# A change to a kernel

A Trainium2 kernel in raw Bass. Each change is traced through the code before it is run; then its result is given, and at the end why.

## The inputs

From the reference program:

~~~python
kernel_name = 'mk_gnn_preln_d2_gnn_r8_0fe3b5'
~~~

The reference program's inputs, by name, type and shape:

~~~text
x: float32 [6250, 64]
src: int32 [200000]
dst: int32 [200000]
edge_attr_64: float32 [200000, 64]
edge_weight: float32 [200000]
L0_gnn_W: float32 [64, 64]
L0_gnn_b: float32 [64]
L1_gnn_W_msg: float32 [128, 64]
L1_gnn_b_msg: float32 [64]
L1_gnn_W_upd: float32 [64, 64]
L1_gnn_b_upd: float32 [64]
L1_gnn_eps: float32 [1]
~~~

## The kernel

This version passes the check below. Parts that the changes do not touch are left out, as marked.

~~~python
import concourse.bass as bass
from concourse import mybir
from contextlib import ExitStack
def two_layer_gnn(
    nc: bass.Bass,
    x: bass.AP,
    src: bass.AP,
    dst: bass.AP,
    edge_attr: bass.AP,
    edge_weight: bass.AP,
    W0: bass.AP,
    b0: bass.AP,
    W_msg: bass.AP,
    b_msg: bass.AP,
    W_upd: bass.AP,
    b_upd: bass.AP,
    eps: bass.AP,
    out: bass.AP,
):
    fp32 = mybir.dt.float32
    i32 = mybir.dt.int32
    u16 = mybir.dt.uint16
# ... lines 23 to 26 left out
    ALU = mybir.AluOpType
    ACT = mybir.ActivationFunctionType
    AX = mybir.AxisListType
    N, D = x.shape
    E = src.shape[0]
    P = 128
    NB = -(-N // P)
    FULL = N // P
    TAIL = N - FULL * P
    KB = 7
    UNITS = NB // KB
    assert UNITS * KB == NB and FULL == NB - 1 and TAIL > 0
    KD = KB * D
    J = 8
    G = P * J
    SLOTS = 4
    NG = -(-E // G)
    NG = -(-NG // SLOTS) * SLOTS
    BODIES = NG // SLOTS
    LAST = NG - 1
    assert (NG - 1) * G < E <= NG * G
    TWICE = NG * G - E
    assert TWICE % J == 0
    WIN = 72
    MAXW = -(-N // WIN)
    DA = D + 1
    HALF = (P, NG - P)
    ROWS2 = (HALF[1] - 1) // 16 * 16
    LN_EPS = 1e-5
    DEG_EPS = 1e-6
    JA = 4
    JH = J - JA
    WT = 10
    KH = 2
    KW = -(-NB // KH)
    WP = 1
    TILES = SLOTS * JA
    COLS = TILES * WT
    RING = 8
    BANKS1 = 4
    GCOLS = JA * WT
    assert KH * KW * WT <= 512 and TILES % RING == 0 and KH * P <= 256 and RING == 2 * JA
    KA = KB
    NA = UNITS
    SPAN = KA * P
    PICKS = 2
    J0 = J - PICKS
    GATHERED = BODIES * JH
    BANKS = (3, 5)
    SPLIT = 2
    ROUND_STEPS = 10 + TILES
    h0_table = nc.dram_tensor("h0_table", (N, D), fp32, kind="Internal").ap()
    p1_table = nc.dram_tensor("p1_table", (N, D), fp32, kind="Internal").ap()
    keys = nc.dram_tensor("keys", (KB, NG, PICKS * P), i16, kind="Internal").ap()
    least = nc.dram_tensor("least", (JA, NG), fp32, kind="Internal").ap()
    QB = (KB + 1) // 2
    BANK = 512
    assert QB * P == BANK and KB * DA <= BANK
    CONSTS = 7
    ctx = ExitStack()
    with ctx:
        def sb(name, shape, dt=fp32):
            return ctx.enter_context(nc.sbuf_tensor(name, shape, dt))
        def sem(name):
            return ctx.enter_context(nc.semaphore(name))
# ... lines 92 to 97 left out
        W1b_sb = sb("W1b_sb", [P, P])
# ... lines 99 to 103 left out
        with nc.sbuf_tensor("adj", [P, KH * KW, COLS], fp32) as adj, \
                nc.sbuf_tensor("hot_p", [P, RING, KH * P], fp32) as hot_p, \
                nc.sbuf_tensor("hot_c", [P, RING, WP, KW * WT], fp32) as hot_c:
# ... lines 107 to 110 left out
        eT = sb("eT", [P, J // 2 * P])
# ... lines 112 to 167 left out
        deg = sb("deg", [P, 2, KB])
        sums_sb = sb("sums_sb", [P, N + WIN])
        idx = sb("idx", [P, SLOTS, J], i32)
        rows = sb("rows", [P, SLOTS, J, DA])
        ea = sb("ea", [P, SLOTS, J * D])
        src_f = ea[:, :, :].rearrange("p s d -> p (s d)").rearrange("p (h e) -> p h e", h=2)
        room = sb("room", [P, 4 * J * D])
        w_raw = room[:, :].rearrange("p (h e) -> p h e", h=2)
        pre = room[:, 0:2 * J * D].rearrange("p (i e) -> p i e", i=2)
        msg = room[:, 2 * J * D:].rearrange("p (i e) -> p i e", i=2)
        hT = room[:, 0:2 * BANK].rearrange("p (i q e) -> p i q e", i=2, q=QB)
        dw = sb("dw", [P, SLOTS, 2, J + 1])
        onehot = sb("onehot", [P, SLOTS * (JH + 1) * WIN])
        hots1 = [onehot[:, i * (JH + 1) * WIN:(i + 1) * (JH + 1) * WIN].rearrange("p (j w) -> p j w", w=WIN)
                 for i in range(SLOTS)]
        spare = h_sb[:, :, :].rearrange("p n d -> p (n d)")
        hots = [onehot[:, i * J * WIN:(i + 1) * J * WIN].rearrange("p (j w) -> p j w", j=J) for i in range(2)]
        hots += [spare[:, i * J * WIN:(i + 1) * J * WIN].rearrange("p (j w) -> p j w", j=J) for i in range(2)]
        msgs = [msg[:, 0, :], msg[:, 1, :]]
        msgs += [spare[:, 2 * J * WIN + i * J * D:2 * J * WIN + (i + 1) * J * D] for i in range(2)]
        wall = room[:, 0:SLOTS * (JH + 1) * DA].rearrange("p (s j f) -> p s j f", s=SLOTS, j=JH + 1)
        wrows = [wall[:, s, :, :] for s in range(SLOTS)]
        tick = sb("tick", [1, SLOTS])
        ps = ctx.enter_context(nc.psum_tensor("ps", [P, 8, 512], fp32))
        psW = [ps[:, 0, 0:WIN], ps[:, 7, 0:WIN]]
        psT = ps[:, 1, :]
        psM = ps[:, 2, :]
        psR = [ps[:, 3:5, :], ps[:, 5:7, :]]
        psU = [ps[:, 1 + i, 0:KB * DA] for i in range(2)]
        psN = [ps[:, 1 + i, 0:KD] for i in range(2)]
        psH = [ps[:, 5 + i, :].rearrange("p (q e) -> p q e", q=QB) for i in range(2)]
        psP = [ps[:, 7 * i, 0:KD] for i in range(2)]
        psS = ps[:, 7, :]
        psG = ps[:, 3, 0:192]
        psC = ps[0:1, 1, 0:2 * P]
        psA = [ps[:, 1 + i, 0:KH * KW * WT] for i in range(BANKS1)]
        psX = ps[:, 5, 0:COLS]
        psL = ps[:, 5, 0:KH * KW * WT]
        psY = ps[:, 6, 0:SLOTS * DA].rearrange("p (s f) -> p s f", f=DA)
        s_w = sem("weights_loaded")
        s_x = [sem(f"x_loaded{u}") for u in range(UNITS)]
        s_src = sem("src_loaded")
        s_dst = sem("dst_loaded")
        s_wt = sem("edge_weight_loaded")
        s_pad = sem("last_block_padded")
# ... lines 213 to 275 left out
        s_win = [sem("window0_summed"), sem("window1_summed")]
        s_acc = [sem("window0_added"), sem("window1_added")]
# ... lines 278 to 280 left out
        s_more_acc = [sem("more_window0_added"), sem("more_window1_added")]
# ... lines 282 to 294 left out
        def unit(t, u):
            return t[:, u * KB:(u + 1) * KB, :]
        def nodes(u):
            return sums_sb[0:D, u * KB * P:(u + 1) * KB * P].rearrange("f (n p) -> f n p", p=P)
        def block_nodes(n):
            return sums_sb[:, n * P:(n + 1) * P]
        @block.sync
        def _(sp):
# ... lines 303 to 309 left out
            def blocks(table, lo, hi):
                return table[lo * P:hi * P, :].rearrange("(n p) d -> p n d", p=P)
            def load_edges(to, a, loaded):
                sp.dma_start(to[:, 0, :], a[0:P * G].rearrange("(r e) -> r e", e=G)).then_inc(loaded, 16)
                sp.dma_start(to[0:ROWS2, 1, :],
                             a[P * G:(P + ROWS2) * G].rearrange("(r e) -> r e", e=G)).then_inc(loaded, 16)
                sp.dma_start(to[ROWS2:HALF[1] - 1, 1, :],
                             a[(P + ROWS2) * G:LAST * G].rearrange("(r e) -> r e", e=G)).then_inc(loaded, 16)
                sp.dma_start(to[HALF[1] - 1:HALF[1], 1, :],
                             a[E - G:E].rearrange("(r e) -> r e", e=G)).then_inc(loaded, 16)
            def load_x(u):
                if u < UNITS - 1:
                    sp.dma_start(unit(x_sb, u), blocks(x, u * KB, (u + 1) * KB)).then_inc(s_x[u], 16)
                else:
                    sp.dma_start(x_sb[:, u * KB:FULL, :], blocks(x, u * KB, FULL)).then_inc(s_x[u], 16)
                    sp.dma_start(x_sb[0:TAIL, FULL, :], x[FULL * P:N, :]).then_inc(s_x[u], 16)
# ... lines 326 to 332 left out
            def store(table, u, done):
                if u < UNITS - 1:
                    sp.dma_start(blocks(table, u * KB, (u + 1) * KB), unit(h_sb, u)).then_inc(done, 16)
                else:
                    sp.dma_start(blocks(table, u * KB, FULL), h_sb[:, u * KB:FULL, :]).then_inc(done, 16)
                    sp.dma_start(table[FULL * P:N, :], h_sb[0:TAIL, FULL, :]).then_inc(done, 16)
            def load_bc(b, q):
                v = keys.rearrange("k g e -> k (g e)")[:, bass.ds((b * SLOTS + q) * (PICKS * P), PICKS * P)]
                sp.dma_start(src_bc[:, q % 2, :, 0:PICKS * P], v.rearrange("(a k) n -> a k n", a=1).to_broadcast(
                    [P, KB, PICKS * P])).then_inc(s_bc[q % 2], 16)
# ... lines 343 to 345 left out
            for half in range(2):
                r = HALF[half]
                sp.wait_ge(s_least, half + 1)
                sp.dma_start(least[:, half * P:half * P + r].rearrange("j g -> g j"),
                             tile_lo[0:r, half, :], allow_slow_non_contiguous=True).then_inc(s_leastw, 16)
            sp.wait_ge(s_leastw, 32)
            sp.dma_start(lo_bc[:, :, :], least.rearrange("(a j) g -> a j g", a=1).to_broadcast(
# ... lines 353 to 368 left out
            for h in range(2):
                sp.dma_start(W1a_sb[h * D:(h + 1) * D, h * D:(h + 1) * D], W_msg[0:D, :]).then_inc(s_w, 16)
                sp.dma_start(W1b_sb[h * D:(h + 1) * D, h * D:(h + 1) * D], W_msg[D:2 * D, :]).then_inc(s_w, 16)
            for h in range(2):
                sp.dma_start(Wu_sb[h * D:(h + 1) * D, :], W_upd).then_inc(s_w, 16)
            sp.dma_start(bu_bc[:, :], b_upd.rearrange("(a n) -> a n", a=1).to_broadcast([P, D])).then_inc(s_w, 16)
            sp.dma_start(eps_sb[:, :], eps.rearrange("(a n) -> a n", a=1).to_broadcast([P, 1])).then_inc(s_w, 16)
            def load_ea(g, s):
                at = E - G if isinstance(g, int) and g == LAST else g * G
                v = edge_attr[bass.ds(at, G), :].rearrange("(j p) d -> p j d", j=J)
                sp.dma_start(ea[:, s, :].rearrange("p (j d) -> p j d", j=J), v).then_inc(s_ea[s], 16)
# ... lines 380 to 382 left out
            def next_bc(b, q):
                sp.wait_ge(s_pick, b * SLOTS + (q - 1))
                load_bc(b, q)
# ... lines 386 to 404 left out
        def _(pool):
# ... lines 406 to 409 left out
            nc.gpsimd.iota(iota_i[:, :], pattern=[[1, KH * P]], base=0, channel_multiplier=0).then_inc(s_const, 1)
            nc.gpsimd.memset(rows[:, :, :, D:DA], 1.0).then_inc(s_const, 1)
            nc.gpsimd.iota(node_i[:, :], pattern=[[0, 1]], base=0,
                           channel_multiplier=1).then_inc(s_const, 1)
# ... lines 414 to 426 left out
                def gathers(turn, tiles):
                    for s in range(SLOTS):
                        pool.wait_ge(s_const, CONSTS)
                        pool.wait_ge(s_idx[s], turn)
                        pool.wait_ge(s_used[s], turn)
                        if s == 0:
                            pool.sem_inc(s_passed, 1)
                        for j in tiles:
                            nc.gpsimd.indirect_dma_start(
                                out=rows[:, s, j, 0:D], out_offset=None, in_=table[:, :],
                                in_offset=bass.IndirectOffsetOnAxis(ap=idx[:, s, j:j + 1].bitcast(u32), axis=0),
                            ).then_inc(s_gat[s], 16)
# ... lines 439 to 442 left out
        def _(act):
            def copy_dw(layer, g, slot):
                if layer == 0:
                    nc.scalar.copy(dw[:, slot, 1, 0:JH].unsqueeze(2), w_tab[:, JA:J, bass.ds(g, 1)])
                    nc.scalar.copy(dw[:, slot, 0, 0:JH + 1].unsqueeze(2),
                                   dst_tab[:, JA:J + 1, bass.ds(g, 1)]).then_inc(s_dw[layer], 1)
                else:
                    nc.scalar.copy(dw[:, slot, 0, 0:J].unsqueeze(2),
                                   dst_tab[:, 0:J, bass.ds(g, 1)]).then_inc(s_dw[layer], 1)
            def copy_scal(g, s):
                nc.scalar.copy(scal[:, s, :, :], adj_tab[:, bass.ds(g, 1), :, :].rearrange(
                    "p g q j -> p (g q) j")).then_inc(s_scal, 1)
            def copy_idx(g, s):
                nc.scalar.copy(idx[:, s, :].unsqueeze(2), src_tab[:, :, bass.ds(g, 1)]).then_inc(s_idx[s], 1)
            def square(layer, u):
                act.wait_ge(s_sub[layer], u + 1)
                if u >= 2:
                    act.wait_ge(s_var[layer], u - 1)
                nc.scalar.activation(sq[:, u % 2, :, :], unit(h_sb, u), ACT.Square).then_inc(s_sq[layer], 1)
            def root(layer, u):
                at = slice(u * KB, (u + 1) * KB)
                act.wait_ge(s_var[layer], u + 1)
                nc.scalar.activation(ln_m[:, 2, at], ln_m[:, 1, at], ACT.Sqrt, bias=ln_eps[:, 0:1],
                                     scale=1.0 / D).then_inc(s_std[layer], 1)
            def high(u):
                nc.scalar.copy(parts[:, 0, :, u, :], unit(h_sb, u)).then_inc(s_hi, 1)
            def take(first, to, done):
                for half in range(2):
                    r = HALF[half]
                    act.wait_ge(s_tr, first + half + 1)
                    for m in range(2):
                        last = nc.scalar.copy(
                            to[:, 4 * m:4 * m + 4, half * P:half * P + r],
                            psR[half][:, m, :].rearrange("p (j g) -> p j g", g=P)[:, :, 0:r])
                    last.then_inc(done, 1)
# ... lines 478 to 501 left out
            def copy_block(b, t):
                act.wait_ge(s_block, b * TILES + (t + 1 + RING))
                nc.scalar.copy(adj[:, :, t * WT:(t + 1) * WT],
                               psA[t % BANKS1].rearrange("p (k w) -> p k w", w=WT)).then_inc(s_adj, 1)
            def copy_blocks(b, s, more):
                for j in range(JA):
                    copy_block(b, s * JA + j)
                if more:
                    act.wait_ge(s_tile, b * TILES + s * JA)
                    copy_scal(b * SLOTS + (s + 3), (s + 3) % SLOTS)
            def copy_sums(b):
                act.wait_ge(s_sumT, b + 1)
                nc.scalar.copy(xs[:, :], psX).then_inc(s_sumTc, 1)
            def hot(layer, b, s):
                act.wait_ge(s_dw[layer], b * SLOTS + (s + 1))
                act.wait_ge(s_done, b * SLOTS + (layer * NG + s + 1))
                for j in range(J):
                    last = nc.scalar.activation(hots[s][:, j, :], iota[:, :], ACT.Abs, scale=-1.0,
                                                bias=dw[:, s, 0, j:j + 1])
                last.then_inc(s_dist[layer], 1)
                act.wait_ge(s_dist[layer], b * SLOTS + (s + 1))
                nc.scalar.activation(hots[s], hots[s], ACT.Relu, scale=-1.0,
                                     bias=1.0).then_inc(s_oh[layer], 1)
            for s in range(SLOTS):
                copy_blocks(0, s, True)
            def weigh(b, s, next_g):
                act.wait_ge(s_gat[s], b * (16 * JH) + 16 * JH)
                copy_idx(next_g, s)
                act.wait_ge(s_dw[0], b * SLOTS + (s + 1))
                act.wait_ge(s_done, b * SLOTS + (s + 1))
                for j in range(JH):
                    last = nc.scalar.activation(wrows[s][:, j, :], rows[:, s, JA + j, :], ACT.Copy,
                                                scale=dw[:, s, 1, j:j + 1])
                last.then_inc(s_used[s], 1)
            def next_dw(b, s):
                act.wait_ge(s_done, b * SLOTS + (s + 1))
                copy_dw(0, b * SLOTS + s, s % SLOTS)
# ... lines 539 to 562 left out
            def copy_hT(v):
                act.wait_ge(s_ht, v + 1)
                if v >= 2:
                    act.wait_ge(s_tab, v - 1)
                    act.wait_ge(s_seed, v - 1)
                nc.scalar.copy(hT[:, v % 2, 0:QB - 1, :], psH[v % 2][:, 0:QB - 1, :])
                nc.scalar.copy(hT[0:D, v % 2, QB - 1, :], psH[v % 2][0:D, QB - 1, :]).then_inc(s_htc, 1)
            def seed(v):
                act.wait_ge(s_htc, v + 1)
                nc.scalar.activation(nodes(v)[:, 0:KB:2, :], hT[0:D, v % 2, :, :], ACT.Copy,
                                     scale=scale1[0:D, 0:1])
                nc.scalar.activation(nodes(v)[:, 1:KB:2, :], hT[D:P, v % 2, 0:QB - 1, :], ACT.Copy,
                                     scale=scale1[D:P, 0:1]).then_inc(s_seed, 1)
            def high_of(u):
                act.wait_ge(s_tabc, u + 1)
                high(u)
# ... lines 579 to 599 left out
            def message(b, s):
                act.wait_ge(s_et, b * SLOTS + (s + 1))
                nc.scalar.copy(eT[:, :], psT[:, :]).then_inc(s_etc, 1)
                hot(1, b, s)
                act.wait_ge(s_used[s], b + (1 + BODIES + 1))
                nc.scalar.activation(msgs[s], pre[:, s % 2, :], ACT.Gelu_apprx_tanh).then_inc(s_msg, 1)
            act.wait_ge(s_tabw[1], (UNITS + 1) * 16)
            act.wait_ge(s_parts, UNITS)
# ... lines 608 to 622 left out
        def _(pe):
            pe.wait_ge(s_const, CONSTS)
            def turn(a, half, to):
                r = HALF[half]
                v = a[0:r, half, :].rearrange("r (j p) -> r j p", j=J)
                for j in range(J):
                    last = nc.tensor.transpose(to[:, j // 4, (j % 4) * P:(j % 4) * P + r],
                                               v[:, j, :], ident[0:r, 0:r])
                last.then_inc(s_tr, 1)
# ... lines 632 to 648 left out
            nc.tensor.matmul(psS[:, 0:NG], ones_row[:, :], row_f[:, 0, :],
                             start=True, stop=True).then_inc(s_base_ps, 1)
            pe.wait_ge(s_wt, 64)
            for half in range(2):
                pe.wait_ge(s_dwt, half + 1)
                turn(w_raw, half, psR[half])
            def picks(b, q):
# ... lines 656 to 669 left out
                last.then_inc(s_picked, 1)
            def block_product(to, one, two):
                for k in range(KH):
                    for i in range(WP):
                        last = nc.tensor.matmul(to[:, k * KW * WT:(k + 1) * KW * WT], one[:, k * P:(k + 1) * P],
                                                two[:, i, :], start=(i == 0), stop=(i == WP - 1))
                return last
            def blocks_of(b, s):
                for j in range(JA):
                    t = s * JA + j
                    pe.wait_ge(s_tile, b * TILES + (t + 1))
                    pe.wait_ge(s_adj, b * TILES + (t + 1))
                    block_product(psA[t % BANKS1], hot_p[:, t % RING, :], hot_c[:, t % RING, :, :]).then_inc(
                        s_block, 1)
            def adjacency_sums(b):
                pe.wait_ge(s_adj, b * TILES + (TILES + BANKS1))
                pe.wait_ge(s_sumTc, b + 1)
                for n in range(NB):
                    h = n % 2 * D
                    last = nc.tensor.matmul(psX[h:h + D, :], h_sb[:, n, :], adj[:, n, :],
                                            start=(n < 2), stop=(n >= NB - 2))
                last.then_inc(s_sumT, 1)
            def sums_back(b):
                pe.wait_ge(s_sumTc, b + 2)
                pe.wait_ge(s_wd, b + 1)
                pe.wait_ge(s_sumc, b + 1)
                for s in range(SLOTS):
                    nc.tensor.matmul(psY[0:GCOLS, s, 0:D], xs[:, s * GCOLS:(s + 1) * GCOLS], eye2[:, :],
                                     start=True, stop=True)
                    last = nc.tensor.matmul(psY[0:GCOLS, s, D:DA],
                                            wd[:, 1, s, :, :].rearrange("p j w -> p (j w)"), ones_col[:, :],
                                            start=True, stop=True)
                last.then_inc(s_sum, 1)
            def further_rounds(b, more):
                with pe.If((more & (1 << SLOTS)) > 0):
                    count = pe.value_load(row_b[0:1, bass.ds(b, 1), 0], min_val=1, max_val=N)
                    before = pe.value_load(row_b[0:1, bass.ds(b, 1), 1], min_val=0, max_val=N * BODIES)
                    pe.wait_ge(s_sumTc, b + 2)
                    pe.sem_inc(s_passed, 1)
                    with pe.Fori(0, count) as i:
                        k = (before + i) * (TILES + 1)
                        for t in range(TILES):
                            pe.wait_ge(s_st, k + (t + 1))
                            block_product(psL, slow_p, slow_c).then_inc(s_sp, 1)
                        pe.wait_ge(s_st, k + (TILES + 1))
                        nc.tensor.matmul(psX[D:DA, :], ones_col[:, :],
                                         slow_wd[:, 1, :, :, :].rearrange("p s j w -> p (s j w)"),
                                         start=True, stop=True)
                        for n in range(NB):
                            last = nc.tensor.matmul(psX[0:D, :], h_sb[:, n, :], adj[:, n, :],
                                                    start=(n == 0), stop=(n == NB - 1))
                        last.then_inc(s_sp, 1)
            def product(layer, s, lhs, width, sets, done):
                n = J if layer else JH + 1
                hot = hots[s] if layer else hots1[s]
                for j in range(n):
                    at = j % sets * width
                    last = nc.tensor.matmul(psW[s % 2][at:at + width, :], lhs(j), hot[:, j, :],
                                            start=(j < sets), stop=(j >= n - sets))
                last.then_inc(done[layer], 1)
            def window(layer, b, s, lhs, width, sets):
                pe.wait_ge(s_oh[layer], b * SLOTS + (s + 1))
                pe.wait_ge(s_acc[layer], b * SLOTS + (s + 1))
                product(layer, s, lhs, width, sets, s_win)
            def more_flags(b):
                return pe.value_load(row_i[0:1, bass.ds(b * SLOTS, 1), 3], min_val=0, max_val=2 ** (SLOTS + 1) - 1)
            def more_windows(layer, b, s, lhs, width, sets, more):
                g = b * SLOTS + s
                with pe.If((more & (1 << s)) > 0):
                    count = pe.value_load(row_i[0:1, bass.ds(g, 1), 1], min_val=1, max_val=MAXW)
                    before = pe.value_load(row_i[0:1, bass.ds(g, 1), 2], min_val=0, max_val=MAXW * NG)
                    with pe.Fori(0, count - 1) as i:
                        pe.wait_ge(s_more_oh[layer], before + i + 1)
                        product(layer, s, lhs, width, sets, s_more_win)
            idle = ident[:, :].bitcast(bf16)
            IDLE = 192
            def busy(n):
                for _ in range(n):
                    nc.tensor.matmul(psG, idle[:, 0:P], idle[:, 0:IDLE], start=True, stop=True)
            pe.wait_ge(s_dwt, 4)
            for s in range(SLOTS):
                blocks_of(0, s)
            adjacency_sums(0)
            def first(b, last_body):
# ... lines 754 to 758 left out
                for s in range(1, SLOTS, 2):
                    if s > 1 and not last_body:
                        blocks_of(b + 1, s - 1)
                    if not last_body:
# ... lines 763 to 765 left out
                    for r in (s - 1, s):
                        if last_body and r == SLOTS - 1:
                            busy(28)
                        pe.wait_ge(s_used[r], b + 2)
# ... lines 770 to 777 left out
            pe.wait_ge(s_done, NG + SLOTS)
            pe.wait_ge(s_acc[0], NG + 2)
            pe.wait_ge(s_w, 16 * 11)
            def sums_product(u, rows_of, W, width, to):
                for k in range(KB):
                    last = nc.tensor.matmul(to[:, k * width:(k + 1) * width], block_nodes(u * KB + k)[0:rows_of, :], W,
                                            start=True, stop=True)
                return last
            for u in range(UNITS + 4):
# ... lines 787 to 791 left out
                if 3 <= u < UNITS + 3:
# ... lines 793 to 796 left out
                    for q in range(QB):
                        w = min(2, KB - 2 * q) * D
                        last = nc.tensor.transpose(psH[v % 2][0:w, q, :],
                                                   unit(h_sb, v)[:, 2 * q:min(2 * q + 2, KB), :].rearrange(
                                                       "p n d -> p (n d)"), ident[:, :])
                    last.then_inc(s_ht, 1)
                if u >= 4:
# ... lines 804 to 807 left out
                    for q in range(QB):
                        w = min(2, KB - 2 * q) * D
                        last = nc.tensor.matmul(psP[v % 2][:, q * P:q * P + w], hT[0:w, v % 2, q, :],
                                                W1a_sb[0:w, 0:w], start=True, stop=True)
                    last.then_inc(s_tab, 1)
            def edge_transpose(b, s, shift):
                slot = (s + shift) % SLOTS
                g = b * SLOTS + (s + shift)
                pe.wait_ge(s_ea[slot], (b + (s + shift) // SLOTS + 1) * 16)
                if shift:
                    pe.wait_ge(s_etc, g)
                for q in range(J // 2):
                    last = nc.tensor.transpose(psT[:, q * P:(q + 1) * P], ea[:, slot, q * P:(q + 1) * P],
                                               ident[:, :])
                last.then_inc(s_et, 1)
            def edge_product(b, s, shift):
                g = b * SLOTS + (s + shift)
                pe.wait_ge(s_etc, g + 1)
                if shift:
                    pe.wait_ge(s_used[s], b + (1 + BODIES + 1))
                for q in range(J // 2):
                    last = nc.tensor.matmul(psM[:, q * P:(q + 1) * P], eT[:, q * P:(q + 1) * P],
                                            W1b_sb[:, :], start=True, stop=True)
                last.then_inc(s_em, 1)
            pe.wait_ge(s_tabc, UNITS)
            edge_transpose(0, 0, 0)
            picks(0, 0)
            edge_product(0, 0, 0)
            def second(b, last_body):
                for s in range(SLOTS):
                    if not (last_body and s == SLOTS - 1):
                        edge_transpose(b, s, 1)
                        picks(b, s + 1)
                    last_group = last_body and s == SLOTS - 1
                    if last_group:
                        pe.wait_ge(s_prow, NG)
                        busy(28)
                    if s % 2:
                        pe.wait_ge(s_msg, b * SLOTS + (s + 1 + 2))
                        for r in (s - 1, s):
                            window(1, b, r, lambda j, r=r: msgs[r][:, j * D:(j + 1) * D], D, 2)
# ... lines 849 to 855 left out
            with pe.Fori(0, BODIES - 1) as b:
                second(b, False)
            second(BODIES - 1, True)
            pe.wait_ge(s_done, 2 * NG + SLOTS)
            pe.wait_ge(s_acc[1], NG + 2)
            for u in range(UNITS):
                if u >= 2:
# ... lines 863 to 866 left out
        def _(dve):
            at = [0, 0]
            def meta(ins):
                at[0] += 1
                ins.then_inc(s_dvm, 1)
                dve.wait_ge(s_dvm, at[0])
            def step(ins):
                at[1] += 1
                ins.then_inc(s_ln, 1)
                dve.wait_ge(s_ln, at[1])
            nc.vector.memset(x_sb[:, FULL, :], 0.0).then_inc(s_pad, 1)
            nc.vector.memset(W1b_sb[:, :], 0.0).then_inc(s_const, 1)
            step(nc.vector.memset(ln_eps[:, :], LN_EPS))
            nc.vector.memset(W1a_sb[:, :], 0.0).then_inc(s_const, 1)
# ... lines 881 to 883 left out
            def m(q, u):
                return ln_m[:, q, u * KB:(u + 1) * KB]
            def mb(q, u):
                return m(q, u).unsqueeze(2).to_broadcast([P, KB, D])
            def centre(layer, u):
                step(nc.vector.tensor_reduce(m(0, u), unit(x_sb, u), AX.X, ALU.add))
                nc.vector.scalar_tensor_tensor(out=unit(h_sb, u), in0=mb(0, u), scalar=-1.0 / D,
                                               in1=unit(x_sb, u), op0=ALU.mult,
                                               op1=ALU.add).then_inc(s_sub[layer], 1)
            def variance(layer, u):
                dve.wait_ge(s_sq[layer], u + 1)
                nc.vector.tensor_reduce(m(1, u), sq[:, u % 2, :, :], AX.X, ALU.add).then_inc(s_var[layer], 1)
            def normed(layer, u):
                dve.wait_ge(s_std[layer], u + 1)
                step(nc.vector.reciprocal(m(3, u), m(2, u)))
                nc.vector.scalar_tensor_tensor(out=unit(h_sb, u), in0=unit(h_sb, u), scalar=0.0,
                                               in1=mb(3, u), op0=ALU.max, op1=ALU.mult).then_inc(s_h[layer], 1)
            def low(u):
                dve.wait_ge(s_hi, u + 1)
                nc.vector.tensor_tensor(parts[:, 1, :, u, :], unit(h_sb, u), parts[:, 0, :, u, :],
                                        ALU.subtract).then_inc(s_parts, 1)
            def highest(out, of):
                meta(nc.vector.tensor_scalar(out, of, 7, None, ALU.logical_shift_right))
                meta(nc.vector.tensor_scalar(out, out, 37, None, ALU.mult))
                meta(nc.vector.tensor_scalar(out, out, 8, None, ALU.logical_shift_right))
            for u in range(UNITS + 2):
                if u < UNITS:
                    dve.wait_ge(s_x[u], 32 if u == UNITS - 1 else 16)
                    centre(0, u)
                if u >= 2:
# ... lines 914 to 929 left out
            for half in range(2):
# ... lines 931 to 933 left out
                nc.vector.scalar_tensor_tensor(out=key[0:r, half, :, :], in0=calc[0:r, :, :], scalar=-float(SPAN),
                                               in1=v, op0=ALU.mult, op1=ALU.add).then_inc(s_key, 1)
                dve.wait_ge(s_key, half + 1)
            dve.wait_ge(s_dstf, 1)
# ... lines 938 to 967 left out
            nc.vector.tensor_tensor_scan(row_f[:, 2, :], row_f[:, 1, :], minus_row[:, :], 0.0,
                                         ALU.add, ALU.add).then_inc(s_rowf, 1)
            dve.wait_ge(s_rowf, 1)
            meta(nc.vector.scalar_tensor_tensor(out=row_f[:, 2, :], in0=row_f[:, 2, :], scalar=1.0,
# ... lines 972 to 1023 left out
            nc.vector.memset(wall[:, :, JH, :], 0.0).then_inc(s_tables, 1)
            def onehots(layer, slot, done):
                to, n = (hots[slot], J) if layer else (hots1[slot], JH + 1)
                nc.vector.tensor_tensor(to, iota[:, :].unsqueeze(1).to_broadcast([P, n, WIN]),
                                        dw[:, slot, 0, 0:n].unsqueeze(2).to_broadcast([P, n, WIN]),
                                        ALU.is_equal).then_inc(done, 1)
            def tile_onehots(one, two, number, done):
                nc.vector.tensor_scalar(one, iota_p[:, :], number(0), None, ALU.is_equal)
                for i in range(WP):
                    last = nc.vector.tensor_scalar(two[:, i, :], iota_c[:, :], number(1), number(2 + i),
                                                   ALU.is_equal, ALU.mult)
                last.then_inc(done, 1)
            def build(b, s):
                dve.wait_ge(s_scal, b * SLOTS + (s + 1))
                for j in range(JA):
                    t = s * JA + j
                    dve.wait_ge(s_block, b * TILES + (t + 1))
                    tile_onehots(hot_p[:, t % RING, :], hot_c[:, t % RING, :, :],
                                 lambda q, j=j, s=s: scal[:, s, q, j:j + 1], s_tile)
            def by_target(to, rel, w, compared, level, done):
                nc.vector.tensor_tensor(to[:, 0, :, :, :], rel.unsqueeze(3).to_broadcast([P, SLOTS, JA, WT]),
                                        iota[:, 0:WT].unsqueeze(1).unsqueeze(1).to_broadcast([P, SLOTS, JA, WT]),
                                        ALU.is_equal).then_inc(compared, 1)
                dve.wait_ge(compared, level)
                nc.vector.tensor_tensor(to[:, 1, :, :, :], to[:, 0, :, :, :],
                                        w.unsqueeze(3).to_broadcast([P, SLOTS, JA, WT]), ALU.mult).then_inc(done, 1)
            def of_body(tab, b):
                return tab[:, 0:JA, bass.ds(b * SLOTS, SLOTS)].rearrange("p j s -> p s j")
            def tile_weights(b):
                by_target(wd, of_body(rel_tab, b), of_body(w_tab, b), s_wdm, b + 1, s_wd)
            def rows_of_sums(b):
                dve.wait_ge(s_sum, b + 1)
                nc.vector.tensor_copy(wall[0:GCOLS, :, JH, :], psY[0:GCOLS, :, :]).then_inc(s_sumc, 1)
            def make_pick(b, q):
                dve.wait_ge(s_bc[q % 2], (b * (SLOTS // 2) + (q // 2 + 1)) * 16)
                nc.vector.tensor_scalar(pick_all[:, q % 2, :].rearrange("p (k e) -> p k e", k=KA),
                                        src_bc[:, q % 2, :, 0:PICKS * P], node_f[:, 0:1], None,
                                        ALU.is_equal).then_inc(s_pick, 1)
            def next_pick(b, q):
                dve.wait_ge(s_picked, b * SLOTS + (q - 1))
                make_pick(b, q)
            def picked_rows(b, q):
                g = b * SLOTS + q
                bank = BANKS[q % 2]
                dve.wait_ge(s_picked, g + 1)
                dve.wait_ge(s_used[q % SLOTS], b + (BODIES + q // SLOTS + 1))
                dve.wait_ge(s_prow, g + 1)
                of = mask[:, bass.ds(g, 1), :, :].rearrange("p g t a -> p (g t) a")
                nc.vector.tensor_tensor(sel[:, :, :, :],
                                        ps[:, bank:bank + PICKS, 0:NA * D].rearrange("p t (a d) -> p t a d", d=D),
                                        of.unsqueeze(3).to_broadcast([P, PICKS, NA, D]), ALU.mult).then_inc(s_sel, 1)
                dve.wait_ge(s_sel, g + 1)
                nc.vector.tensor_reduce(rows[:, q % SLOTS, J0:J, 0:D],
                                        sel[:, :, :, :].rearrange("p t a d -> p t d a"),
                                        AX.X, ALU.add).then_inc(s_prow, 1)
            def more_flags(b):
                return dve.value_load(row_i[0:1, bass.ds(b * SLOTS, 1), 3], min_val=0, max_val=2 ** (SLOTS + 1) - 1)
            def base_of(b, s):
                return dve.value_load(row_i[0:1, bass.ds(b * SLOTS + s, 1), 0], min_val=0, max_val=N - 1)
            def sums(layer, b, s, width, base, more):
                g = b * SLOTS + s
                par = s % 2
                dve.wait_ge(s_win[layer], b * SLOTS + (s + 1))
                dve.wait_ge(s_acc[layer], b * SLOTS + (s + 2))
                to = sums_sb[0:width, bass.ds(base, WIN)]
                nc.vector.tensor_tensor(to, to, psW[par][0:width, :], ALU.add).then_inc(s_acc[layer], 1)
                with dve.If((more & (1 << s)) > 0):
                    count = dve.value_load(row_i[0:1, bass.ds(g, 1), 1], min_val=1, max_val=MAXW)
                    before = dve.value_load(row_i[0:1, bass.ds(g, 1), 2], min_val=0, max_val=MAXW * NG)
                    dve.wait_ge(s_acc[layer], b * SLOTS + (s + 3))
                    dve.sem_inc(s_passed, 1)
                    with dve.Fori(0, count - 1) as i:
                        k = before + i + 1
                        n = J if layer else JH + 1
                        nc.vector.tensor_scalar_add(dw[:, s, 0, 0:n], dw[:, s, 0, 0:n],
                                                    -float(WIN)).then_inc(s_more_dw[layer], 1)
                        dve.wait_ge(s_more_dw[layer], k)
                        onehots(layer, s, s_more_oh[layer])
                        dve.wait_ge(s_more_win[layer], k)
                        at_node = nc.s_assert_within(base + i * WIN + WIN, 0, N - 1, skip_runtime_bounds_check_because=(
                            "a group has just enough windows to reach its greatest target, which is below N"))
                        to = sums_sb[0:width, bass.ds(at_node, WIN)]
                        nc.vector.tensor_tensor(to, to, psW[par][0:width, :], ALU.add).then_inc(s_more_acc[layer], 1)
                        dve.wait_ge(s_more_acc[layer], k)
                nc.vector.memset(tick[:, s:s + 1], 0.0).then_inc(s_done, 1)
            def further_rounds(b, more):
                with dve.If((more & (1 << SLOTS)) > 0):
                    count = dve.value_load(row_b[0:1, bass.ds(b, 1), 0], min_val=1, max_val=N)
                    before = dve.value_load(row_b[0:1, bass.ds(b, 1), 1], min_val=0, max_val=N * BODIES)
                    with dve.Fori(0, count) as i:
                        done = before + i
                        base, steps = done * ROUND_STEPS, [0]
                        def one(ins):
                            steps[0] += 1
                            ins.then_inc(s_sv, 1)
                            dve.wait_ge(s_sv, base + steps[0])
                            dve.sem_inc(s_passed, 1)
                        rel = of_body(rel_tab, b)
                        at = lo_row[:, :, bass.ds(b * SLOTS, SLOTS)].rearrange("p j s -> p s j")
                        one(nc.vector.tensor_scalar_add(rel, rel, -float(WT)))
                        one(nc.vector.tensor_tensor(slow[:, 0, :, :], of_body(a_tab, b), rel, ALU.add))
                        one(nc.vector.tensor_scalar(slow[:, 1, :, :], rel, WT - 0.5, None, ALU.is_lt))
                        one(nc.vector.scalar_tensor_tensor(out=slow[:, 2, :, :], in0=rel, scalar=-0.5,
                                                           in1=slow[:, 1, :, :], op0=ALU.is_gt, op1=ALU.mult))
                        one(nc.vector.tensor_copy(slow_scal[:, :, :, :], adj_tab[:, bass.ds(b * SLOTS, SLOTS), :, :]))
                        one(nc.vector.tensor_tensor(slow_scal[:, :, 1, :], slow[:, 0, :, :], slow[:, 2, :, :],
                                                    ALU.mult))
                        by_target(slow_wd, rel, of_body(w_tab, b), s_sv, base + (steps[0] + 1), s_sv)
                        steps[0] += 2
                        dve.wait_ge(s_sv, base + steps[0])
                        dve.sem_inc(s_passed, 1)
                        one(nc.vector.tensor_scalar(at, at, float(WT), float(N - 1), ALU.add, ALU.min))
                        one(nc.vector.tensor_copy(slow_at[:, :, :], at))
                        for t in range(TILES):
                            s, j = t // JA, t % JA
                            tile_onehots(slow_p[:, :], slow_c[:, :, :],
                                         lambda q, j=j, s=s: slow_scal[:, s, q, j:j + 1], s_st)
                            dve.wait_ge(s_sp, done * (TILES + 1) + (t + 1))
                            last = nc.vector.tensor_copy(adj[:, :, t * WT:(t + 1) * WT],
                                                         psL.rearrange("p (k w) -> p k w", w=WT))
                        last.then_inc(s_st, 1)
                        dve.wait_ge(s_sp, (done + 1) * (TILES + 1))
                        dve.sem_inc(s_passed, 1)
                        for t in range(TILES):
                            to = dve.value_load(slow_at[0:1, t // JA, t % JA:t % JA + 1], min_val=0, max_val=N - 1)
                            to = sums_sb[0:DA, bass.ds(to, WT)]
                            one(nc.vector.tensor_tensor(to, to, psX[0:DA, t * WT:(t + 1) * WT], ALU.add))
                        assert steps[0] == ROUND_STEPS
# ... lines 1152 to 1164 left out
            def next_build(b, s):
                build(b + s // SLOTS, s % SLOTS)
# ... lines 1167 to 1194 left out
            def residual(u):
                dve.wait_ge(s_agg, u + 1)
                agg = psU[u % 2].rearrange("p (n f) -> p n f", f=DA)
                step(nc.vector.tensor_scalar_add(deg[:, 0, :], agg[:, :, D], DEG_EPS))
                step(nc.vector.reciprocal(deg[:, 1, :], deg[:, 0, :]))
                step(nc.vector.tensor_tensor(unit(h_sb, u), agg[:, :, 0:D],
                                             deg[:, 1, :].unsqueeze(2).to_broadcast([P, KB, D]), ALU.mult))
                nc.vector.scalar_tensor_tensor(out=unit(x_sb, u), in0=unit(h_sb, u), scalar=0.0, in1=unit(x_sb, u),
                                               op0=ALU.max, op1=ALU.add).then_inc(s_x1, 1)
                dve.wait_ge(s_x1, u + 1)
            def table_rows(u):
                dve.wait_ge(s_tab, u + 1)
                nc.vector.tensor_tensor(unit(h_sb, u), psP[u % 2].rearrange("p (n d) -> p n d", d=D),
                                        bm_bc[:, :].unsqueeze(1).to_broadcast([P, KB, D]), ALU.add).then_inc(s_tabc, 1)
            dve.wait_ge(s_w, 16 * 11)
            nc.vector.tensor_scalar_add(scale1[:, :], eps_sb[:, :], 1.0).then_inc(s_scale, 1)
# ... lines 1211 to 1217 left out
                if 1 <= u <= UNITS:
                    variance(1, u - 1)
                if u >= 4:
                    table_rows(u - 4)
                if u >= UNITS + 2:
                    low(u - (UNITS + 2))
            for u in range(2, UNITS):
                low(u)
            dve.wait_ge(s_seed, UNITS)
            dve.wait_ge(s_cleared, 1)
            def message_sum(b, s, shift):
                slot = (s + shift) % SLOTS
                g = b * SLOTS + (s + shift)
                dve.wait_ge(s_em, g + 1)
                dve.wait_ge(s_gat[slot], 16 * GATHERED
                            + (b + (s + shift) // SLOTS + 1) * (16 * J0))
                dve.wait_ge(s_prow, g + 2)
                dve.wait_ge(s_msg, g + 1)
                nc.vector.tensor_tensor(pre[:, slot % 2, :].rearrange("p (j d) -> p j d", d=D),
                                        psM.rearrange("p (j d) -> p j d", d=D), rows[:, slot, :, 0:D],
                                        ALU.add).then_inc(s_used[slot], 1)
            picked_rows(0, 0)
            message_sum(0, 0, 0)
            def second(b, last_body):
                for s in range(SLOTS):
                    if not last_body or s < 2:
                        next_pick(b, s + 2)
                    if s == 0:
                        more = more_flags(b)
                    if s % 2 == 0:
                        even = base_of(b, s)
                    else:
                        odd = base_of(b, s)
                    if not (last_body and s == SLOTS - 1):
                        picked_rows(b, s + 1)
                        message_sum(b, s, 1)
                    if s % 2:
                        sums(1, b, s - 1, P, even, more)
                        sums(1, b, s, P, odd, more)
            with dve.Fori(0, BODIES - 1) as b:
                second(b, False)
            second(BODIES - 1, True)
            for u in range(UNITS + 1):
                if u < UNITS:
                    dve.wait_ge(s_fin_mm, u + 1)
                    nc.vector.tensor_tensor(unit(h_sb, u), psN[u % 2].rearrange("p (n d) -> p n d", d=D),
                                            bu_bc[:, :].unsqueeze(1).to_broadcast([P, KB, D]),
                                            ALU.add).then_inc(s_fin_b, 1)
                if u:
                    dve.wait_ge(s_fin_g, u)
                    nc.vector.tensor_tensor(unit(h_sb, u - 1), unit(h_sb, u - 1), unit(x_sb, u - 1),
                                            ALU.add).then_inc(s_fin, 1)
_INS = ["x", "src", "dst", "edge_attr_64", "edge_weight", "L0_gnn_W", "L0_gnn_b", "L1_gnn_W_msg",
        "L1_gnn_b_msg", "L1_gnn_W_upd", "L1_gnn_b_upd", "L1_gnn_eps"]
_OUTS = [((6250, 64), "float32")]
def kernel(**inputs):
# ... lines 1274 to 1279 left out
    for name in _INS:
        a = _np.ascontiguousarray(inputs[name])
        arrays[f"in_{name}_dram"] = a
        args.append(nc.dram_tensor(f"in_{name}_dram", a.shape, _mybir.dt.from_np(a.dtype), kind="ExternalInput").ap())
    for i, (shape, dtype) in enumerate(_OUTS):
        dt = _mybir.dt.from_np(_np.dtype(dtype))
        args.append(nc.dram_tensor(f"out_{i}_dram", shape, dt, kind="ExternalOutput").ap())
# ... lines 1287 to 1291 left out
~~~

## The check

Each version is built for the chip and then run in the instruction-level simulator with its race detector on. The run must end, and the outputs must be finite and agree with the reference within bounds. A version can fail by a data race, a semaphore race, a deadlock, NaN or inf, wrong values, a read of memory that it has not written, or a refusal by the build. The simulator fills memory that was never written with NaN and refuses most reads of bytes that still belong to an earlier tile.

## Change 1, to the kernel above

~~~diff
--- before.py
+++ after.py
@@ -190,8 +190,10 @@
         tick = sb("tick", [1, SLOTS])
         ps = ctx.enter_context(nc.psum_tensor("ps", [P, 8, 512], fp32))
         psW = [ps[:, 0, 0:WIN], ps[:, 7, 0:WIN]]
-        psT = ps[:, 1, :]
-        psM = ps[:, 2, :]
+        psW2 = [ps[:, 0, i * (BANK // 2):i * (BANK // 2) + WIN] for i in range(2)]
+        psT = ps[:, 7, :]
+        psM = [ps[:, 1 + h, 0:BANK // 2] for h in range(2)]
+        psM2 = ps[:, 1:3, 0:BANK // 2].rearrange("p h (q d) -> p q h d", d=D)
         psR = [ps[:, 3:5, :], ps[:, 5:7, :]]
         psU = [ps[:, 1 + i, 0:KB * DA] for i in range(2)]
         psN = [ps[:, 1 + i, 0:KD] for i in range(2)]
@@ -724,12 +726,13 @@
                 hot = hots[s] if layer else hots1[s]
                 for j in range(n):
                     at = j % sets * width
-                    last = nc.tensor.matmul(psW[s % 2][at:at + width, :], lhs(j), hot[:, j, :],
+                    to = (psW2 if layer else psW)[s % 2][at:at + width, :]
+                    last = nc.tensor.matmul(to, lhs(j), hot[:, j, :],
                                             start=(j < sets), stop=(j >= n - sets))
                 last.then_inc(done[layer], 1)
             def window(layer, b, s, lhs, width, sets):
                 pe.wait_ge(s_oh[layer], b * SLOTS + (s + 1))
-                pe.wait_ge(s_acc[layer], b * SLOTS + (s + 1))
+                pe.wait_ge(s_acc[layer], b * SLOTS + (s + (2 if layer and s % 2 == 0 else 1)))
                 product(layer, s, lhs, width, sets, s_win)
             def more_flags(b):
                 return pe.value_load(row_i[0:1, bass.ds(b * SLOTS, 1), 3], min_val=0, max_val=2 ** (SLOTS + 1) - 1)
@@ -826,8 +829,10 @@
                 if shift:
                     pe.wait_ge(s_used[s], b + (1 + BODIES + 1))
                 for q in range(J // 2):
-                    last = nc.tensor.matmul(psM[:, q * P:(q + 1) * P], eT[:, q * P:(q + 1) * P],
-                                            W1b_sb[:, :], start=True, stop=True)
+                    for h in range(2):
+                        at = slice(h * D, (h + 1) * D)
+                        last = nc.tensor.matmul(psM[h][:, q * D:(q + 1) * D], eT[at, q * P:(q + 1) * P],
+                                                W1b_sb[at, at], start=True, stop=True)
                 last.then_inc(s_em, 1)
             pe.wait_ge(s_tabc, UNITS)
             edge_transpose(0, 0, 0)
@@ -1083,10 +1088,11 @@
             def sums(layer, b, s, width, base, more):
                 g = b * SLOTS + s
                 par = s % 2
-                dve.wait_ge(s_win[layer], b * SLOTS + (s + 1))
+                dve.wait_ge(s_win[layer], b * SLOTS + (s + (2 if layer and par == 0 else 1)))
                 dve.wait_ge(s_acc[layer], b * SLOTS + (s + 2))
                 to = sums_sb[0:width, bass.ds(base, WIN)]
-                nc.vector.tensor_tensor(to, to, psW[par][0:width, :], ALU.add).then_inc(s_acc[layer], 1)
+                summed = (psW2 if layer else psW)[par][0:width, :]
+                nc.vector.tensor_tensor(to, to, summed, ALU.add).then_inc(s_acc[layer], 1)
                 with dve.If((more & (1 << s)) > 0):
                     count = dve.value_load(row_i[0:1, bass.ds(g, 1), 1], min_val=1, max_val=MAXW)
                     before = dve.value_load(row_i[0:1, bass.ds(g, 1), 2], min_val=0, max_val=MAXW * NG)
@@ -1103,7 +1109,7 @@
                         at_node = nc.s_assert_within(base + i * WIN + WIN, 0, N - 1, skip_runtime_bounds_check_because=(
                             "a group has just enough windows to reach its greatest target, which is below N"))
                         to = sums_sb[0:width, bass.ds(at_node, WIN)]
-                        nc.vector.tensor_tensor(to, to, psW[par][0:width, :], ALU.add).then_inc(s_more_acc[layer], 1)
+                        nc.vector.tensor_tensor(to, to, summed, ALU.add).then_inc(s_more_acc[layer], 1)
                         dve.wait_ge(s_more_acc[layer], k)
                 nc.vector.memset(tick[:, s:s + 1], 0.0).then_inc(s_done, 1)
             def further_rounds(b, more):
@@ -1233,8 +1239,8 @@
                             + (b + (s + shift) // SLOTS + 1) * (16 * J0))
                 dve.wait_ge(s_prow, g + 2)
                 dve.wait_ge(s_msg, g + 1)
-                nc.vector.tensor_tensor(pre[:, slot % 2, :].rearrange("p (j d) -> p j d", d=D),
-                                        psM.rearrange("p (j d) -> p j d", d=D), rows[:, slot, :, 0:D],
+                nc.vector.tensor_tensor(pre[:, slot % 2, :].rearrange("p (q h d) -> p q h d", h=2, d=D), psM2,
+                                        rows[:, slot, :, 0:D].rearrange("p (q h) d -> p q h d", h=2),
                                         ALU.add).then_inc(s_used[slot], 1)
             picked_rows(0, 0)
             message_sum(0, 0, 0)
~~~

### Trace

1. The diff, hunk by hunk.
- Layout: `psW2` puts two 72-column windows in bank 0 (columns 0 and 256). `psT` moves from bank 1 to bank 7. `psM` becomes two halves of 256 columns in banks 1 and 2, and `psM2` views both.
- PE `product`/`window`: layer 1 writes `psW2`, and an even group waits `s_acc[1]` one higher.
- PE `edge_product`: eight matmuls with K=64 replace four with K=128.
- DVE `sums`: layer 1 reads `psW2`, and an even group waits `s_win[1]` one higher. The reads in the further windows follow.
- DVE `message_sum`: 4-D views of `pre`, `psM2` and `rows`.

2. Does the split product give the same numbers? `eT[:, q*P:(q+1)*P]` holds the transpose of `ea` columns q·128 to q·128+127, so row h·64+d is feature d of j=2q+h. The diagonal blocks of `W1b_sb` are filled by `W1b_sb[h * D:(h + 1) * D, h * D:(h + 1) * D]`, both from `W_msg[D:2 * D, :]`. The old product multiplied the off-diagonal zeros, and the new one takes `W1b_sb[at, at]` directly. For q=0, h=0, j=0 lands in bank 1 columns 0–63; for q=1, h=1, j=3 lands in bank 2 columns 64–127; for q=3, h=1, j=7 lands in bank 2 columns 192–255. 4·64 = 256 = BANK//2, so it fits. `psM2[p,q,h,d]` reads bank 1+h, column q·64+d, and `rows` and `pre` split j as (q h). The orders agree.

3. Are the operands legal? `lhsT` and `rhs` both start at partition 0 or both at 64, which gives row tiles at 0 and 64; the output is 128 partitions by 64 columns in one bank. The add has one PSUM input and three free dims, as in the `by_target` operands. The Trainium skill's page on PSUM warns that writes from different row tiles into one bank collide. Here h=0 always writes bank 1 and h=1 always bank 2, so the two row tiles never share a bank. Every matmul is a closed group with `start=True, stop=True`, so clearing the bits of a bank loses no data.

4. Who else uses banks 1 and 2 when `psM` is written? `edge_product(g)` waits `s_used[s] >= b + (1 + BODIES + 1)`, with s the slot of group g-1, so `message_sum` of g-1 has finished reading both halves. The first, `edge_product(0,0,0)`, follows `pe.wait_ge(s_tabc, UNITS)`, which DVE reaches only after its `psU` reads in `residual`: `table_rows` runs last in that chain. At the end, PE writes `psU` after `s_done >= 2*NG+SLOTS`, hence after every `message_sum`. `s_em` rides on the last matmul, and matmuls complete in order, so both banks are covered.

5. Bank 7 for `psT`. Earlier users are `psS`, the layer 0 `psW[1]` and `psP[1]`. The layer 0 windows are covered by PE's `pe.wait_ge(s_acc[0], NG + 2)` and `s_done`; `psP[1]` is read by `table_rows`, and `s_tabc >= UNITS` comes before the first `edge_transpose`. In layer 1 no window uses bank 7 now. Later transposes wait `s_etc >= g`, so ACT's copy of the previous group is over. For g=1 that is one copy, for g=2 two. This closes.

6. Bank 0 now holds both layer 1 windows: can DVE read one while PE writes the other? The start value of `s_acc[1]` must be 2, since `sums` of group 0 waits 2 and PE ends at NG+2. Sums of group k leaves k+3.
- Groups 0, 1: window(0) waits acc ≥ 2, window(1) waits ≥ 2. DVE sums(0) waits `s_win[1]` ≥ 2, thus both products; sums(1) waits ≥ 2.
- Groups 2, 3: window(2) waits acc ≥ 4, thus sums(1) added; window(3) waits ≥ 4. DVE waits win ≥ 4.
- Last pair, NG-2 and NG-1: window waits acc ≥ NG, left by sums(NG-3); DVE waits win ≥ NG.
The odd wait g+1 equals the even wait of its pair, so no read is open during either product.

7. Does the odd window's `start` spoil the even one? It clears bits over bank 0 in the quadrants written, not data. The even group has stopped by then. Inside one window the two sets write partitions 0–63 and 64–127, separate quadrants of column tiles. Sums are intact.

8. Further windows. PE's `more_windows` for the even group writes `psW2[0]` while the odd result sits in the same bank. DVE is then between `onehots` and `dve.wait_ge(s_more_win[layer], k)`, reading no PSUM; the odd data stay. For the odd group, `s_more_oh` comes after DVE waited `s_acc >= b*SLOTS+(s+3)`, so its first read is over.

9. But `s_acc` is raised before the further windows. Could window(2) write bank 0 while DVE still reads a further window of group 1? PE also waits `s_msg >= b*SLOTS+(s+1+2)`, for s=3 the value 6. Starting at 2, that is message(3), which needs `message_sum(3)` by DVE. DVE issues that at s=2, after sums(1) at s=1, whose loop ends in `dve.wait_ge(s_more_acc[layer], k)`. The read is ordered before the write. Across bodies the same holds: windows of the next pair need a message sum issued after the previous sums.

10. Deadlock: sums(even) now needs the odd product first. Lines 849 to 855 (in `second`) are left out; if `more_windows` stood between the two windows, PE would await `s_more_oh` from a DVE stuck on `s_win`. The printed DVE order constrains this: at s=1, `message_sum(b, s, 1)` precedes `sums(1, b, s - 1, ...)` and needs `s_em` of group 2. The printed part of `second` before the gap issues no `edge_product`, which even s needs too, outside `if s % 2`. A `more_windows` inside the window loop would therefore already hang before the change whenever it ran, the last pair apart. That points to it following both windows, though the line itself is unseen.

11. Without further windows, the pair at s=1 waits on `s_oh` and `s_msg` of groups 0 and 1, which come from ACT; neither depends on sums(0). At s=3, acc ≥ 4 comes from DVE at s=1, which needs only group 2's product, issued by PE before s=3. The loop does not close on itself.

12. Other users of the names `psM` and `psT` in left-out parts (`first`, `picks`, prologue) cannot be read. `picks` has its banks 3–6 through `BANKS`, and `busy` uses bank 3; neither meets banks 0, 1, 2 or 7.

13. Weighing: no fault was found in the printed lines. The riskiest new access is the DVE read of `psW2[0]` in the bank where PE writes `psW2[1]`; it is closed by the raised `s_win` wait for even groups and the raised `s_acc` wait in `window`, with the `s_msg` wait for further windows. What remains is the unseen placement of `more_windows`. The forecast is a pass.

Verdict before the run: it passes the check (chance of passing: 88 in 100).

### Result

The version passed the check. It also gave the right result on a Trainium2 chip.

## Why change 1 passed

A near version failed with a data race:

~~~text
PsumBankConflict: PSUM bank conflict (core 0): DVE READ(ps) and the earlier PE WRITE(ps) both use PSUM bank 0, partitions 0-31, and nothing orders them: the earlier instruction is PE instruction #15076 and engine DVE is only synchronized with PE instructions through #15069.
Prior Instruction I-3791 :  PE Matmult out=[dt.float32@ps_set+256:[[4096, 64], [1, 72]]] in=[dt.float32@h_sb_set+1008:[[3136, 128], [1, 72]], dt.float32@h_sb_set+2048:[[3136, 128], [1, 64]]] start_tensor_calc=False stop_tensor_calc=True tile_size=(128, 64) tile_position=(0, 0) 
[cut]
~~~

From that version to this one:

~~~diff
--- before.py
+++ after.py
@@ -192,7 +192,7 @@
         psW = [ps[:, 0, 0:WIN], ps[:, 7, 0:WIN]]
         psW2 = [ps[:, 0, i * (BANK // 2):i * (BANK // 2) + WIN] for i in range(2)]
-        psT = ps[:, 1, :]
-        psM = [ps[:, 2, 0:BANK // 2], ps[:, 7, 0:BANK // 2]]
-        psM2 = ps[:, 2:8:5, 0:BANK // 2].rearrange("p h (q d) -> p q h d", d=D)
+        psT = ps[:, 7, :]
+        psM = [ps[:, 1 + h, 0:BANK // 2] for h in range(2)]
+        psM2 = ps[:, 1:3, 0:BANK // 2].rearrange("p h (q d) -> p q h d", d=D)
         psR = [ps[:, 3:5, :], ps[:, 5:7, :]]
         psU = [ps[:, 1 + i, 0:KB * DA] for i in range(2)]
@@ -733,5 +733,5 @@
             def window(layer, b, s, lhs, width, sets):
                 pe.wait_ge(s_oh[layer], b * SLOTS + (s + 1))
-                pe.wait_ge(s_acc[layer], b * SLOTS + (s + 1))
+                pe.wait_ge(s_acc[layer], b * SLOTS + (s + (2 if layer and s % 2 == 0 else 1)))
                 product(layer, s, lhs, width, sets, s_win)
             def more_flags(b):
@@ -1089,5 +1089,5 @@
                 g = b * SLOTS + s
                 par = s % 2
-                dve.wait_ge(s_win[layer], b * SLOTS + (s + 1))
+                dve.wait_ge(s_win[layer], b * SLOTS + (s + (2 if layer and par == 0 else 1)))
                 dve.wait_ge(s_acc[layer], b * SLOTS + (s + 2))
                 to = sums_sb[0:width, bass.ds(base, WIN)]
~~~

The weakest place is bank 0, which now holds both layer 1 windows. The rule, from the message and the Trainium skill's PSUM page, is that ordering goes by bank and quadrant, so disjoint columns do not help.

The raised `s_win` wait keeps it, and the raised `s_acc` wait states the other direction directly. With `dve.wait_ge(s_win[layer], b * SLOTS + (s + (2 if layer and par == 0 else 1)))`, the even group's read starts only after both products; for groups 0 and 1 both waits are 2. With the raised `s_acc` wait in `window`, the next pair's even product waits until the previous odd group's first addition is done. The unchanged `s_msg` wait of step 9 already orders that too, because DVE issues the message sum it depends on after that addition.

The near version lacks both. Its write at `ps_set+256` starts where `psW2[1]` does. Its operands decode as `h_sb_set+1008` = 576 + 6·72 and `h_sb_set+2048` = 1664 + 6·64, which is j=6 of slot 3. The message gives the read no columns, but the printed waits leave slot 2's `psW2[0]`: slot 3's product waits until slot 1's addition is done, and `sums` of slot 3 waits for that whole product. DVE synchronized only through #15069, before #15076, fits a wait that ends at the even product. That read is what the raised `s_win` wait orders. Restoring one wait alone was not run.

Before the change the pair lay in banks 0 and 7.

The trace in hindsight. Step 6 decided it, and its counts hold: window(2) waits 4, DVE waits 4, the last pair waits NG. Step 9 rightly covers further windows through `s_msg` 6 = 2 + 4 messages.

False, step 4: "PE writes `psU`" at the end. The printed final loop reads `psN[u % 2]`; these are the same banks, 1 and 2, so the closure stands.

False, step 11: "needs only group 2's product". DVE at s=1 also waits for `s_win` 2, that is both window products, and for `s_picked`.

Steps 4 to 6 leave out `psP[0]` in bank 0; `s_tabc >= UNITS` covers it too. Steps 10 and 12 lean on left-out lines; the pass settles step 10's deadlock doubt for the simulator's inputs, and the chip run gave the right result.

To carry over. When two PSUM tiles that alternate between engines are moved into one bank, recount every wait so that neither tile is read while the other is being written, in both directions across the pair, since the conflict goes by bank and quadrant and not by column.
